# A change to a kernel

A Trainium2 kernel in raw Bass. Each change is traced through the code before it is run; then its result is given, and at the end why.

## The inputs

The reference program's inputs, by name, type and shape:

~~~text
L0_attn_x: float32 [4, 256, 256]
L0_attn_Wq: float32 [256, 256]
L0_attn_Wkv_down: float32 [64, 256]
L0_attn_Wk_up: float32 [256, 64]
L0_attn_Wv_up: float32 [256, 64]
L0_attn_Wo: float32 [256, 256]
L0_ffn_w_fc: float32 [1024, 256]
L0_ffn_w_proj: float32 [256, 1024]
~~~

## The kernel

This version passes the check below. Parts that the changes do not touch are left out, as marked.

~~~python
import concourse.bass as bass
from concourse import mybir
from contextlib import ExitStack
B, T, C, L, H, F = 4, 256, 256, 64, 16, 1024
HD = C // H
P = 128
WINDOW, SINK = 64, 4
TT_ = T // P
CC = C // P
FC = F // P
G = 4
NT = H // G
BLK = 64
VW = HD + 1
QB = 128.0
# ... lines 16 to 23 stand in the diff
    bf16, fp16 = mybir.dt.bfloat16, mybir.dt.float16
    ALU = mybir.AluOpType
# ... lines 26 to 28 left out
    with ctx:
        def sb(name, shape, dt):
            return ctx.enter_context(nc.sbuf_tensor(name, shape, dt))
        def sem(name):
            return ctx.enter_context(nc.semaphore(name))
# ... lines 34 to 37 left out
        mask1 = sb("mask1", [P, T - BLK], bf16)
        msink = sb("msink", [P, H * SINK], bf16)
        bias = sb("bias", [BIAS_ROWS, 2 * H + 1, P], bf16)
        mov = sb("mov", [BIAS_ROWS, T], bf16)
        rowlo = sb("rowlo", [P, 1], fp32)
# ... lines 43 to 49 stand in the diff
        wvu_r = sb("wvu_r", [P, CC, L], fp32)
# ... lines 51 to 78 stand in the diff
        ve1 = sb("ve1", [P, TT_], fp32)
        rs1 = sb("rs1", [P, TT_], fp32)
# ... lines 81 to 86 left out
        gx = sb("gx", [P, TT_], fp32)
        gxr = sb("gxr", [P, TT_], fp32)
# ... lines 89 to 99 stand in the diff
        KL = sb("KL", [P, NT, T], fp16)
        BDH = sb("BDH", [P, NT, P], fp16)
        BDL = sb("BDL", [P, NT, P], fp16)
        VH = sb("VH", [P, 3, H, VW], fp16)
        VL = sb("VL", [P, 3, H, VW], fp16)
        vs32 = sb("vs32", [H * SINK, H, HD], fp32)
# ... lines 106 to 112 left out
        EH = sb("EH", [P, G, NT, T], fp16)
        EL = sb("EL", [P, G, NT, T], fp16)
        ES32 = sb("ES32", [H * SINK, T], fp32)
        ESH = sb("ESH", [H * SINK, T], fp16)
# ... lines 117 to 123 stand in the diff
        gl = sb("gl", [P, TT_, F], fp32)
        sth = sb("sth", [P, TT_, 2, 6], fp32)
# ... lines 126 to 137 left out
        ring = [ctx.enter_context(nc.psum_tensor(f"ring{i}", [P, 2, 512], fp32)) for i in range(3)]
        aux = ctx.enter_context(nc.psum_tensor("aux", [P, 512], fp32))
        acc = ctx.enter_context(nc.psum_tensor("acc", [P, 512], fp32))
        def stage(name, per):
            return sem(name), per, 0
        primed = []
        def primed_stage(name, per):
            primed.append(sem(name))
            return primed[-1], per, 1
        ld_id = sem("ld_id"); ld_const = sem("ld_const"); ld_w = [sem(f"ld_w{n}") for n in ("q", "kv", "ku", "vu", "o")]; ld_wf = sem("ld_wf"); ld_wp = sem("ld_wp")
        ld_x = stage("ld_x", 16); ld_res = stage("ld_res", 16); st_out = primed_stage("st_out", 16)
        memsets = sem("memsets")
# ... lines 150 to 162 stand in the diff
        gx_ok = stage("gx_ok", TT_); tx_ok = stage("tx_ok", TT_); a1_ok = stage("a1_ok", 1)
        pool_f = stage("pool_f", 4)
        s1 = stage("s1", 6); s1s = stage("s1s", 1); red1 = primed_stage("red1", 6); red1s = stage("red1s", 1)
# ... lines 166 to 172 stand in the diff
        xa_ok = primed_stage("xa_ok", TT_); o_ok = primed_stage("o_ok", TT_)
        DF, DB = 9, 11
        dve_f = stage("dve_f", DF); dve_b = stage("dve_b", DB)
        def wait(eng, st, b, k=None):
            s, per, start = st
            v = b * per + (per if k is None else k) + start
            if not isinstance(v, int) or v > start:
                eng.wait_ge(s, v)
        def wait_before(eng, st, b):
            wait(eng, st, b, 0)
# ... lines 183 to 187 left out
        out_v = out.rearrange("b (i p) c -> b p i c", p=P)
        USES = (
# ... lines 190 to 196 stand in the diff
        NU = len(USES)
        assert NU % 3 == 0
        AT = {(n, i): u for u, (n, i, _) in enumerate(USES)}
        def take(eng, name, i, b, back, front):
            u = AT[(name, i)]
# ... lines 202 to 232 left out
        def _(sp):
# ... lines 234 to 237 left out
            for dst, src in ((rowlo, c_rowlo), (gmask, c_gmask), (vsmask, c_vsmask), (idh, c_idh), (VSH, c_vsones),
# ... lines 239 to 241 left out
                sp.dma_start(view, src).then_inc(ld_const, 16)
            def body(b, back, front):
# ... lines 244 to 246 left out
                if back:
                    wait_before(sp, xa_ok, b)
                    sp.dma_start(xres[:], x_v[b]).then_inc(ld_res[0], 16)
# ... lines 250 to 254 left out
        def _(pool):
            for n, (dst, v) in enumerate(((neghalf, -0.5), (wsq, 0.0), (ones, 1.0), (BDH, 0.0), (BDL, 0.0),
                                          (VH, 1.0), (VL, 0.0), (VSL, 0.0))):
                nc.gpsimd.memset(dst[:], v).then_inc(memsets, 1)
            pool.wait_ge(memsets, N_SET)
# ... lines 260 to 268 stand in the diff
                wait(pool, exh, b, r + 1)
                if r == 0:
                    wait_before(pool, pv, b)
                at = (slice(None), slice(2 * gp, 2 * gp + 2), slice(2 * tp, 2 * tp + 2))
                nc.gpsimd.tensor_tensor(EL[at].rearrange("p g t q -> p g (t q)"), E32[:, r % 2],
                                        EH[at].rearrange("p g t q -> p g (t q)"), ALU.subtract).then_inc(el_ok[0], 1)
            def body(b, back, front):
                if front:
                    f = b + 1
                    wait_apart(pool, var1, f)
                    nc.gpsimd.tensor_scalar(ve1[:], mv1[:, :, 1], LN_EPS, None, ALU.add).then_inc(pool_f[0], 1)
                    wait(pool, pool_f, f, 1)
                    nc.gpsimd.tensor_tensor(rs1[:], ve1[:], neghalf[:, 0:TT_], ALU.pow).then_inc(rstd1[0], 1)
# ... lines 282 to 284 left out
                if front:
                    wait_apart(pool, gx_ok, f)
                    nc.gpsimd.tensor_scalar(ve2[:], mv2[:, :, 1], FFN_EPS, None, ALU.add).then_inc(pool_f[0], 1)
                    wait(pool, pool_f, f, 2)
                    nc.gpsimd.tensor_tensor(rs2[:], ve2[:], neghalf[:, 0:TT_], ALU.pow).then_inc(pool_f[0], 1)
                    wait(pool, pool_f, f, 3)
                    nc.gpsimd.tensor_tensor(ga1[:], rs2[:], gx[:], ALU.mult).then_inc(pool_f[0], 1)
# ... lines 292 to 296 left out
                    nc.gpsimd.tensor_scalar(a1[:], ga1[:], gam128[:, 0:1], None, ALU.mult).then_inc(a1_ok[0], 1)
                if back:
# ... lines 299 to 301 left out
                    nc.gpsimd.tensor_tensor(ESL[:], ES32[:], ESH[:], ALU.subtract).then_inc(els[0], 1)
                    for i in range(TT_):
                        wait_apart(pool, gh_ok, b, i + 1)
                        nc.gpsimd.tensor_scalar(veh[:, i:i + 1], mvh[:, i, 1:2], FFN_EPS, None, ALU.add).then_inc(pool_b[0], 1)
                        wait(pool, pool_b, b, 3 * i + 1)
                        nc.gpsimd.tensor_tensor(rsh[:, i:i + 1], veh[:, i:i + 1], neghalf[:, 0:1], ALU.pow).then_inc(pool_b[0], 1)
                        wait(pool, pool_b, b, 3 * i + 2)
                        nc.gpsimd.tensor_tensor(ga2[:, i:i + 1], rsh[:, i:i + 1], gh[:, i:i + 1], ALU.mult).then_inc(pool_b[0], 1)
# ... lines 310 to 312 left out
                        nc.gpsimd.tensor_scalar(a2[:, i:i + 1], ga2[:, i:i + 1], gam128[:, 1:2], None, ALU.mult).then_inc(a2_ok[0], 1)
            schedule(pool, body)
        @block.scalar
        def _(act):
            for n, (dst, src) in enumerate(((wq_r[:], wq.rearrange("(c p) k -> p c k", p=P)), (wkv_r[:], wkv),
                                            (wku_r[:], wku.rearrange("(c p) k -> p c k", p=P)),
# ... lines 319 to 325 stand in the diff
                rows = w.shape[0]
# ... lines 327 to 345 stand in the diff
                    for i in range(TT_):
                        wait(act, fc, b, i + 1)
# ... lines 348 to 350 left out
                        nc.scalar.activation(gl[:, i, :], ring[AT[("fc", i)] % 3][:].rearrange("p a n -> p (a n)"),
                                             ACT.Gelu, scale=a1[:, i:i + 1]).then_inc(gelu[0], 1)
                    for r in range(4):
# ... lines 354 to 358 left out
                        src = ring[AT[("p2", r)] % 3]
# ... lines 360 to 363 left out
                        nc.scalar.activation(E32[:, r % 2], src[:], ACT.Exp, scale=un[:, 0:1]).then_inc(ex[0], 1)
                        nc.scalar.activation(EH[at].rearrange("p g t q -> p g (t q)"), src[:], ACT.Exp, scale=un[:, 0:1]).then_inc(exh[0], 1)
                    wait(act, s2s, b)
                    for e in (ES32, ESH):
                        nc.scalar.activation(e[:], aux[0:H * SINK, 0:T], ACT.Exp, scale=un[0:H * SINK, 0:1]).then_inc(exs[0], 1)
# ... lines 369 to 371 left out
                if front:
                    wait(act, tr_x, f)
# ... lines 374 to 380 stand in the diff
                    if not back:
                        weights()
# ... lines 383 to 391 stand in the diff
                    nc.scalar.activation(qh[:], ring[AT[("f_q", 0)] % 3][:].rearrange("p a n -> p (a n)"), ACT.Copy).then_inc(qh_ok[0], 1)
                    wait(act, mm_k, f)
# ... lines 394 to 400 stand in the diff
                    else:
# ... lines 402 to 408 stand in the diff
                    for i in range(TT_):
                        wait(act, tr_h, b, i + 1)
                        if i == 0:
                            wait_before(act, pr, b)
                        nc.scalar.activation(t2h[:, i].rearrange("p k n -> p (k n)"), ring[AT[("t2T", i)] % 3][:].rearrange("p a n -> p (a n)"),
# ... lines 414 to 420 stand in the diff
                    nc.scalar.activation(tern[:, 1, c * C:(c + 1) * C], wpr_r[:, c // 4, (c % 4) * C:(c % 4 + 1) * C], ACT.Abs,
                                         accum_out=wsum[:, 1, c:c + 1]).then_inc(w_abs, 1)
            def weights_transposed():
                for c in range(CC):
                    act.wait_ge(w_tr, 4 + c)
                    nc.scalar.activation(fcT[:, c, :], ring[1 + c][:, 0, :].bitcast(fp16), ACT.Copy).then_inc(w_ev, 1)
            schedule(act, body)
        @block.vector
        def _(dve):
            def flat(t):
                return t.rearrange("p a n -> p (a n)")
            pro = [0]
            def did_pro(ins):
                pro[0] += 1
                ins.then_inc(dve_pro, 1)
            def settle_pro():
# ... lines 437 to 453 stand in the diff
                                        apply_absolute_value=True).then_inc(w_abs, 1)
            def weights():
                dve.wait_ge(w_tot, 1)
                did_pro(nc.vector.tensor_reduce(out=gam[:], in_=acc[:, 0:2 * FC].rearrange("p (a c) -> p a c", a=2), axis=AX.X, op=ALU.add))
                settle_pro()
                nc.vector.tensor_scalar(gam128[:], gam[:], 1.0 / (F * C * QB), None, ALU.mult).then_inc(means, 1)
# ... lines 460 to 464 left out
            def ternary(n):
# ... lines 466 to 468 left out
                nc.vector.scalar_tensor_tensor(out=tern[:, n], in0=w, scalar=thr[:, n:n + 1], in1=neg_t[:, n],
                                               op0=ALU.is_gt, op1=ALU.subtract).then_inc(w_tern, 1)
            def second_transposed():
                for j, slot in enumerate((acc, aux)):
                    dve.wait_ge(w_tr, 6 + j)
                    nc.vector.tensor_copy(prT[:, 4 * j:4 * j + 4, :], slot[:].bitcast(fp16).rearrange("p (k c) -> p k c", k=4)).then_inc(w_ev, 1)
            def body(b, back, front):
# ... lines 476 to 482 left out
                if back:
                    for r in range(6):
                        wait(dve, s1, b, r + 1)
                        src = ring[AT[("p1", r)] % 3]
# ... lines 487 to 502 left out
                    nc.vector.tensor_scalar(mhl[:, :, 0, :], mm[:], -1.0, None, ALU.mult).then_inc(m_ok[0], 1)
                    wait(dve, m_ok, b, 1)
                    nc.vector.scalar_tensor_tensor(out=mhl[:, :, 1, :], in0=mm[:], scalar=-1.0, in1=mhl[:, :, 0, :],
                                                   op0=ALU.mult, op1=ALU.subtract).then_inc(m_ok[0], 1)
                    wait(dve, mT, b)
                    wait_before(dve, s2s, b)
                    nc.vector.tensor_copy(mov[BLK:BLK + 2 * H, :], aux[BLK:BLK + 2 * H, 0:T // 2].bitcast(bf16)).then_inc(mT_ok[0], 1)
                if front:
# ... lines 511 to 520 left out
                    if back:
                        wait(dve, tr_x, b)
                    for i in range(TT_):
                        nc.vector.tensor_scalar(xn[:, i, :], xin[:, i, :], mv1[:, i, 0:1], rs1[:, i:i + 1],
                                                ALU.subtract, ALU.mult).then_inc(xn_ok[0], 1)
# ... lines 526 to 541 left out
                    did(nc.vector.reciprocal(gxr[:], gx[:]), "f")
                    settle("f")
# ... lines 544 to 549 stand in the diff
                        wait(dve, gelu, b, i + 1)
                        for j in range(2):
                            did(nc.vector.bn_stats(sth[:, i, j, :], gl[:, i, 512 * j:512 * j + 512]), "b")
                        settle("b", wait_apart)
                        did(nc.vector.bn_aggr(mvh[:, i, :], flat(sth[:, i])), "b")
                        settle("b")
                        nc.vector.tensor_scalar(nmh[:, i:i + 1], mvh[:, i, 0:1], -1.0, None, ALU.mult).then_inc(nm_ok[0], 1)
                    for i in range(TT_):
# ... lines 558 to 561 left out
                                                apply_absolute_value=True).then_inc(gh_ok[0], 1)
                        wait(dve, gh_ok, b, i + 1)
                        did(nc.vector.reciprocal(ghr[:, i:i + 1], gh[:, i:i + 1]), "b")
                        settle("b")
                        nc.vector.tensor_scalar(t2s[:, i, :], ch[:, i, :], ghr[:, i:i + 1], QB, ALU.mult, ALU.mult).then_inc(t2[0], 1)
                if back:
                    for i in range(TT_):
                        wait(dve, pv, b, i + 1)
                        o = (acc if i == 0 else aux)[:, 0:H * VW].rearrange("p (h d) -> p h d", h=H)
                        did(nc.vector.reciprocal(rden[:, i, :], o[:, :, HD]), "b")
# ... lines 572 to 585 stand in the diff
                    wait(dve, qh_ok, f)
                    if not back:
                        dve.wait_ge(ld_const, N_CONST)
                        dve.wait_ge(memsets, N_SET)
                    nc.vector.scalar_tensor_tensor(out=flat(Q), in0=qh[:], scalar=rowlo[:, 0:1],
# ... lines 591 to 598 stand in the diff
                        o = bass.AP(o.tensor, o.offset, [o.ap[0], [P + SINK, NT], [NT * SINK, G], [1, SINK]])
# ... lines 600 to 610 stand in the diff
                    nc.vector.tensor_tensor(VSL[:, :, 0:HD], vs32[:], VSH[:, :, 0:HD], ALU.subtract).then_inc(vs_ok[0], 1)
# ... lines 612 to 614 left out
                if back:
                    for i in range(TT_):
# ... lines 617 to 626 stand in the diff
                        wait(dve, pr, b, i + 1)
                        wait(dve, a2_ok, b, i + 1)
                        nc.vector.scalar_tensor_tensor(out=ob[:, i, :], in0=acc[:, i * C:(i + 1) * C], scalar=a2[:, i:i + 1],
                                                       in1=xat[:, i, :], op0=ALU.mult, op1=ALU.add).then_inc(o_ok[0], 1)
                assert not front or steps["f"] == DF, steps
# ... lines 632 to 634 left out
        def _(pe):
            def flat(t):
                return t.rearrange("p a n -> p (a n)")
# ... lines 638 to 642 left out
            last.then_inc(w_tr, 1)
            pe.wait_ge(ld_w[1], 16)
            for c in range(CC):
                nc.tensor.transpose(ring[1][:, 0, c * L:(c + 1) * L], wkv_r[:, c * P:(c + 1) * P], idf[0:L, 0:L])
            for n, w in enumerate((wku_r, wvu_r)):
                pe.wait_ge(ld_w[2 + n], 16)
# ... lines 649 to 662 stand in the diff
                nc.tensor.matmul(acc[:, 0:2 * FC], ones[:], flat(wsum), start=True, stop=True).then_inc(w_tot, 1)
            def weights():
                wait(pe, q_ok, 0)
                wait(pe, kl_ok, 0)
                pe.wait_ge(w_tern, 1)
                for c in range(CC):
# ... lines 669 to 671 left out
                    last.then_inc(w_tr, 1)
                pe.wait_ge(w_tern, 2)
                pe.wait_ge(means, 1)
                wait(pe, vs_ok, 0, 1)
                for j, slot in enumerate((acc, aux)):
# ... lines 677 to 680 left out
                    last.then_inc(w_tr, 1)
                pe.wait_ge(w_ev, N_EV + 4)
                pe.wait_ge(ld_const, N_CONST)
            def body(b, back, front):
                f = b + 1
                def slot(name, i=0):
                    return take(pe, name, i, b, back, front)
                def fc_tile(i):
                    if i == 0:
                        wait(pe, th_ok, b); wait(pe, tl_ok, b)
# ... lines 691 to 696 left out
                if back:
                    wait(pe, q_ok, b); wait(pe, kh_ok, b)
# ... lines 699 to 712 left out
                    wait(pe, vs_ok, b)
# ... lines 714 to 726 left out
                    wait(pe, mT_ok, b); wait(pe, kl_ok, b)
# ... lines 728 to 746 left out
                    nc.tensor.matmul(aux[:, 0:T], bias[:, 2 * H, :], mov[:], start=True, stop=False, skip_group_check=True)
                    for t in range(NT):
                        for K in (BDH, BDL):
                            last = nc.tensor.matmul(aux[:, 0:T], K[:, t, :], Q[:, t, :], start=False,
                                                    stop=(t == NT - 1 and K is BDL), skip_group_check=True)
                    last.then_inc(s2s[0], 1)
# ... lines 753 to 759 stand in the diff
                            nc.tensor.transpose(s[:, 0, c * T + i * P:c * T + (i + 1) * P], xn[:, i, c * P:(c + 1) * P], idf[:])
                    wait(pe, tx_ok, f)
                    for c in range(CC):
# ... lines 763 to 790 stand in the diff
                    wait(pe, exh, b)
# ... lines 792 to 798 stand in the diff
                                             start=(n == 0), stop=False, skip_group_check=True)
                        for h in range(H):
                            t, g = divmod(h, G)
                            parts = ((0, P, 0, 0),) if i == 0 else ((0, BLK, P, 1), (BLK, BLK, P + BLK, 2))
                            for p0, m, q0, v in parts:
# ... lines 804 to 820 stand in the diff
                    for i in range(TT_):
                        wait(pe, t2, b, i + 1)
                        s = slot("t2T", i)
# ... lines 824 to 826 left out
                    wait(pe, y_ok, b)
                    if front:
                        wait(pe, vs_ok, f)
# ... lines 830 to 833 left out
                    for i in range(TT_):
                        wait(pe, t2h_ok, b, i + 1)
                        wait(pe, t2l_ok, b, i + 1)
                        for k in range(FC):
                            for src in (t2h, t2l):
# ... lines 839 to 849 stand in the diff
    import numpy as np
# ... lines 851 to 875 left out
    mov[0:BLK] = np.tile(np.eye(BLK), (1, T // BLK))
# ... lines 877 to 903 left out
~~~

## The check

Each version is built for the chip and then run in the instruction-level simulator with its race detector on. The run must end, and the outputs must be finite and agree with the reference within bounds. A version can fail by a data race, a semaphore race, a deadlock, NaN or inf, wrong values, a read of memory that it has not written, or a refusal by the build. The simulator fills memory that was never written with NaN and refuses most reads of bytes that still belong to an earlier tile. The race detector takes semaphore waits and drains, with what follows from them, as order. Queue order serves between TensorE's matmuls and transposes, except in the row-tile case below; on another engine it does not order a compute instruction's write after an earlier compute instruction's read, whatever the distance. It also counts as data races, when nothing orders them, two engines on one PSUM bank and 32-partition quadrant, reads included; two matmuls from different row tiles of one tiling mode into one bank and quadrant; and two Pool instructions in which different Q7 cores both read or both write the same 16 partitions, the cores being counted from each operand's start partition. A wait on an engine's compute instruction covers its earlier compute instructions. Most reads of SBUF or PSUM bytes last written under another tensor's name are refused, padding included.

## Change 1, to the kernel above

~~~diff
--- before.py
+++ after.py
@@ -16,8 +16,9 @@
 LN_EPS, FFN_EPS = 1e-5, 1e-6
 BIAS_ROWS = BLK + 2 * H + SINK
 MASKED = -(2.0 ** 100)
-TOP = 2.0 ** 14
-LEAST = 2.0 ** -56
+NORM = 2.0 ** 8
+KV_SCALE = 2.0 ** -6
+LEAST = 2.0 ** -32
 def layer_kernel(nc, x, wq, wkv, wku, wvu, wo, wfc, wproj, c_idf, c_idh, c_idb, c_mask0, c_mask1,
                  c_msink, c_bias, c_mov, c_rowlo, c_gmask, c_vsmask, c_vsones, out):
     fp32, fp32r = mybir.dt.float32, mybir.dt.float32r
@@ -43,7 +44,7 @@
         gmask = sb("gmask", [P, G], fp32)
         vsmask = sb("vsmask", [H * SINK, H], fp32)
         ones = sb("ones", [P, P], fp32)
-        neghalf = sb("neghalf", [P, 3], fp32)
+        neghalf = sb("neghalf", [P, 5], fp32)
         wq_r = sb("wq_r", [P, CC, C], fp32)
         wkv_r = sb("wkv_r", [L, C], fp32)
         wku_r = sb("wku_r", [P, CC, L], fp32)
@@ -51,28 +52,28 @@
         wo_r = sb("wo_r", [P, CC, C], fp32)
         wfc_r = sb("wfc_r", [P, FC, C], fp32)
         wpr_r = sb("wpr_r", [P, CC, F], fp32)
-        wqT = sb("wqT", [P, CC, H, 2, HD], fp32)
-        wkvT = sb("wkvT", [P, CC, L], fp32)
-        wkT = sb("wkT", [L, H, 2, HD], fp32)
-        wvT = sb("wvT", [L, C], fp32)
-        woT = sb("woT", [P, CC, C], fp32)
+        wqT = sb("wqT", [P, 2, CC, H, 2, HD], fp16)
+        wkvT = sb("wkvT", [P, 2, CC, L], fp16)
+        wkT = sb("wkT", [L, 2, H, 2, HD], fp16)
+        wvT = sb("wvT", [L, 2, C], fp16)
+        woT = sb("woT", [P, 2, CC, C], fp16)
         neg_t = sb("neg_t", [P, 2, FC * C], fp16)
         tern = sb("tern", [P, 2, FC * C], fp16)
         fcT = sb("fcT", [P, CC, F], fp16)
         prT = sb("prT", [P, FC, C], fp16)
         wsum = sb("wsum", [P, 2, FC], fp32)
-        wsq = sb("wsq", [P, 4, 2], fp32)
-        junk = sb("junk", [P, 4, CC * C], bf16)
-        frob = sb("frob", [P, 4], fp32)
-        uvw = sb("uvw", [P, 3], fp32)
-        ruvw = sb("ruvw", [P, 3], fp32)
-        buvw = sb("buvw", [P, 3], fp32)
-        sc = sb("sc", [P, 3], fp32)
-        un = sb("un", [P, 2], fp32)
         gam = sb("gam", [P, 2], fp32)
         thr = sb("thr", [P, 2], fp32)
         nthr = sb("nthr", [P, 2], fp32)
         gam128 = sb("gam128", [P, 2], fp32)
+        wsq = sb("wsq", [P, 5, 2], fp32)
+        junk = sb("junk", [P, 5, CC * C], bf16)
+        sq = sb("sq", [P, 5], fp32)
+        rsq = sb("rsq", [P, 5], fp32)
+        root = sb("root", [P, 5], fp32)
+        sc = sb("sc", [P, 5], fp32)
+        rr = sb("rr", [P, 2], fp32)
+        un = sb("un", [P, 2], fp32)
         xin = sb("xin", [P, TT_, C], fp32)
         st1 = sb("st1", [P, TT_, 6], fp32)
         mv1 = sb("mv1", [P, TT_, 2], fp32)
@@ -89,11 +90,14 @@
         ga1 = sb("ga1", [P, TT_], fp32)
         a1 = sb("a1", [P, TT_], fp32)
         txs = sb("txs", [P, TT_, C], fp32)
-        xnT = sb("xnT", [P, CC, T], fp32)
+        xhT = sb("xhT", [P, CC, T], fp16)
+        xlT = sb("xlT", [P, CC, T], fp16)
         thT = sb("thT", [P, CC, T], fp16)
         tlT = sb("tlT", [P, CC, T], fp16)
-        latT = sb("latT", [L, T], fp32)
-        latS = sb("latS", [L, H, SINK], fp32)
+        latH = sb("latH", [L, T], fp16)
+        latL = sb("latL", [L, T], fp16)
+        latSH = sb("latSH", [L, H, SINK], fp16)
+        latSL = sb("latSL", [L, H, SINK], fp16)
         qh = sb("qh", [P, NT * T], fp16)
         Q = sb("Q", [P, NT, T], fp16)
         KH = sb("KH", [P, NT, T], fp16)
@@ -117,7 +121,8 @@
         ESL = sb("ESL", [H * SINK, T], fp16)
         rden = sb("rden", [P, TT_, H], fp32)
         y = sb("y", [P, TT_, C], fp32)
-        yT = sb("yT", [P, CC, T], fp32)
+        yhT = sb("yhT", [P, CC, T], fp16)
+        ylT = sb("ylT", [P, CC, T], fp16)
         xres = sb("xres", [P, TT_, C], fp32)
         xat = sb("xat", [P, TT_, C], fp32)
         ob = sb("ob", [P, TT_, C], fp32)
@@ -150,13 +155,13 @@
         N_SET = 8
         N_CONST = 16 * 11
         passed = sem("passed")
-        w_tr = sem("w_tr"); w_ev = sem("w_ev"); w_sq = sem("w_sq"); w_sqtot = sem("w_sqtot"); bounds = sem("bounds"); roots = sem("roots"); scales = sem("scales"); undo = sem("undo"); w_abs = sem("w_abs"); w_tot = sem("w_tot"); w_tern = sem("w_tern")
+        w_tr = sem("w_tr"); w_ev = sem("w_ev"); w_sq = sem("w_sq"); w_lo = sem("w_lo"); w_sqtot = sem("w_sqtot"); bounds = sem("bounds"); roots = sem("roots"); scales = sem("scales"); undo = sem("undo"); w_abs = sem("w_abs"); w_tot = sem("w_tot"); w_tern = sem("w_tern")
         dve_pro = sem("dve_pro"); means = sem("means")
         pool_pro = sem("pool_pro")
         tr_x = stage("tr_x", 1); mm_lat = stage("mm_lat", 1); mm_q = stage("mm_q", 1)
         mm_k = stage("mm_k", 1); mm_v = stage("mm_v", 1); mm_vs = stage("mm_vs", 1)
-        xnT_ok = stage("xnT_ok", 1); th_ok = stage("th_ok", 1); tl_ok = stage("tl_ok", 1)
-        lat_ok = stage("lat_ok", 2); qh_ok = stage("qh_ok", 1); q_ok = stage("q_ok", 1)
+        xh_ok = stage("xh_ok", 1); xl_ok = stage("xl_ok", 1); th_ok = stage("th_ok", 1); tl_ok = stage("tl_ok", 1)
+        lath_ok = stage("lath_ok", 2); latl_ok = stage("latl_ok", 2); qh_ok = stage("qh_ok", 1); q_ok = stage("q_ok", 1)
         kh_ok = stage("kh_ok", 1); kl_ok = stage("kl_ok", 1); bd_ok = stage("bd_ok", 2)
         vh_ok = stage("vh_ok", 1); v_ok = stage("v_ok", 1); vs_ok = stage("vs_ok", 3)
         var1 = stage("var1", TT_); rstd1 = stage("rstd1", 1); xn_ok = stage("xn_ok", TT_)
@@ -166,7 +171,7 @@
         m_ok = stage("m_ok", 2); mT = primed_stage("mT", 1); mT_ok = stage("mT_ok", 1)
         s2 = stage("s2", 4); s2s = primed_stage("s2s", 1); ex = primed_stage("ex", 4); exh = stage("exh", 4); el_ok = primed_stage("el_ok", 4); exs = stage("exs", 2); els = stage("els", 1)
         pv = primed_stage("pv", TT_); y_ok = stage("y_ok", TT_); tr_y = primed_stage("tr_y", 1)
-        yT_ok = stage("yT_ok", 1); mm_wo = primed_stage("mm_wo", 1)
+        yh_ok = stage("yh_ok", 1); yl_ok = stage("yl_ok", 1); mm_wo = primed_stage("mm_wo", 1)
         fc = stage("fc", TT_); gelu = primed_stage("gelu", TT_); nm_ok = stage("nm_ok", TT_); ch_ok = stage("ch_ok", TT_); t2 = primed_stage("t2", TT_); gh_ok = stage("gh_ok", TT_)
         tr_h = stage("tr_h", TT_); t2h_ok = stage("t2h_ok", TT_); t2l_ok = primed_stage("t2l_ok", TT_)
         pr = primed_stage("pr", TT_); a2_ok = primed_stage("a2_ok", TT_); pool_b = stage("pool_b", 6)
@@ -190,7 +195,7 @@
             [("p1", r, [(red1, r + 1)]) for r in range(6)]
             + [("fc", i, [(gelu, i + 1)]) for i in range(TT_)]
             + [("p2", r, [(exh, r + 1)]) for r in range(4)]
-            + [("f_tr", 0, [(xnT_ok, 1), (th_ok, 1), (tl_ok, 1)]), ("f_q", 0, [(q_ok, 1)]),
+            + [("f_tr", 0, [(xl_ok, 1), (tl_ok, 1)]), ("f_q", 0, [(q_ok, 1)]),
                ("f_k", 0, [(kl_ok, 1)]), ("f_v", 0, [(v_ok, 1)])]
             + [("t2T", i, [(t2l_ok, i + 1)]) for i in range(TT_)]
         )
@@ -260,9 +265,9 @@
             for s in primed:
                 pool.sem_inc(s, 1)
             pool.wait_ge(bounds, 1)
-            nc.gpsimd.tensor_tensor(ruvw[:], uvw[:], neghalf[:], ALU.pow).then_inc(pool_pro, 1)
+            nc.gpsimd.tensor_tensor(rsq[:], sq[:], neghalf[:], ALU.pow).then_inc(pool_pro, 1)
             pool.wait_ge(pool_pro, 1)
-            nc.gpsimd.tensor_tensor(buvw[:], uvw[:], ruvw[:], ALU.mult).then_inc(roots, 1)
+            nc.gpsimd.tensor_tensor(root[:], sq[:], rsq[:], ALU.mult).then_inc(roots, 1)
             def low_half(b, r):
                 gp, tp = divmod(r, 2)
                 wait(pool, ex, b, r + 1)
@@ -319,7 +324,7 @@
                                             (wvu_r[:], wvu.rearrange("(c p) k -> p c k", p=P)),
                                             (wo_r[:], wo.rearrange("(c p) k -> p c k", p=P)))):
                 act.dma_start(dst, src).then_inc(ld_w[n], 16)
-            for n, w in enumerate((wq_r, wkv_r, wku_r, wvu_r)):
+            for n, w in enumerate((wq_r, wkv_r, wku_r, wvu_r, wo_r)):
                 act.wait_ge(ld_w[n], 16)
                 if n == 0:
                     act.wait_ge(memsets, N_SET)
@@ -327,19 +332,17 @@
                 flat = w[:].rearrange("p a k -> p (a k)") if len(w.shape) == 3 else w[:]
                 nc.scalar.activation(junk[0:rows, n, 0:flat.shape[1]], flat, ACT.Square, accum_out=wsq[0:rows, n, 0:1]).then_inc(w_sq, 1)
             act.wait_ge(w_tr, 1)
-            act.wait_ge(scales, 2)
+            act.wait_ge(scales, 1)
             for c in range(CC):
-                for d in range(2):
-                    nc.scalar.activation(wqT[:, c, :, d, :], ring[0][:, c, 0:C].rearrange("p (h e) -> p h e", h=H),
-                                         ACT.Copy, scale=sc[:, 0:1]).then_inc(w_ev, 1)
+                nc.scalar.activation(wqT[:, 0, c, :, :, :], ring[0][:, c, 0:C].rearrange("p (h e) -> p h e", h=H).unsqueeze(2).to_broadcast([P, H, 2, HD]),
+                                     ACT.Copy, scale=sc[:, 0:1]).then_inc(w_ev, 1)
             act.wait_ge(w_tr, 2)
-            nc.scalar.activation(wkvT[:], ring[1][:, 0, 0:CC * L].rearrange("p (c l) -> p c l", c=CC), ACT.Copy).then_inc(w_ev, 1)
-            for d in range(2):
-                nc.scalar.activation(wkT[:, :, d, :], ring[1][0:L, 1, 0:C].rearrange("p (h e) -> p h e", h=H),
-                                     ACT.Copy, scale=sc[0:L, 1:2]).then_inc(w_ev, 1)
-            nc.scalar.activation(wvT[:], ring[1][0:L, 1, C:2 * C], ACT.Copy, scale=sc[0:L, 2:3]).then_inc(w_ev, 1)
+            nc.scalar.activation(wkvT[:, 0], ring[1][:, 0, 0:CC * L].rearrange("p (c l) -> p c l", c=CC), ACT.Copy, scale=sc[:, 1:2]).then_inc(w_ev, 1)
+            nc.scalar.activation(wkT[:, 0], ring[1][0:L, 1, 0:C].rearrange("p (h e) -> p h e", h=H).unsqueeze(2).to_broadcast([L, H, 2, HD]),
+                                 ACT.Copy, scale=sc[0:L, 2:3]).then_inc(w_ev, 1)
+            nc.scalar.activation(wvT[:, 0], ring[1][0:L, 1, C:2 * C], ACT.Copy, scale=sc[0:L, 3:4]).then_inc(w_ev, 1)
             act.wait_ge(w_tr, 3)
-            nc.scalar.activation(woT[:], ring[2][:, :, 0:C], ACT.Copy).then_inc(w_ev, 1)
+            nc.scalar.activation(woT[:, 0], ring[2][:, :, 0:C], ACT.Copy, scale=sc[:, 4:5]).then_inc(w_ev, 1)
             def body(b, back, front):
                 f = b + 1
                 if back:
@@ -374,7 +377,7 @@
                     src = ring[AT[("f_tr", 0)] % 3]
                     if back:
                         wait(act, mm_q, b)
-                    nc.scalar.activation(xnT[:], src[:, 0, :].rearrange("p (c t) -> p c t", c=CC), ACT.Copy).then_inc(xnT_ok[0], 1)
+                    nc.scalar.activation(xhT[:], src[:, 0, :].rearrange("p (c t) -> p c t", c=CC), ACT.Copy).then_inc(xh_ok[0], 1)
                     if back:
                         wait(act, fc, b)
                     nc.scalar.activation(thT[:], src[:, 1, :].rearrange("p (c t) -> p c t", c=CC), ACT.Copy).then_inc(th_ok[0], 1)
@@ -383,9 +386,9 @@
                     wait(act, mm_lat, f)
                     if back:
                         wait(act, mm_vs, b)
-                    nc.scalar.activation(latT[:], aux[0:L, 0:T], ACT.Copy).then_inc(lat_ok[0], 1)
-                    nc.scalar.activation(latS[:], aux[0:L, 0:SINK].unsqueeze(1).to_broadcast([L, H, SINK]),
-                                         ACT.Copy).then_inc(lat_ok[0], 1)
+                    nc.scalar.activation(latH[:], aux[0:L, 0:T], ACT.Copy).then_inc(lath_ok[0], 1)
+                    nc.scalar.activation(latSH[:], aux[0:L, 0:SINK].unsqueeze(1).to_broadcast([L, H, SINK]),
+                                         ACT.Copy).then_inc(lath_ok[0], 1)
                     wait(act, mm_q, f)
                     if back:
                         wait(act, q_ok, b)
@@ -394,7 +397,7 @@
                     if back:
                         wait(act, s2s, b)
                     nc.scalar.activation(KH[:].rearrange("p t n -> p (t n)"), ring[AT[("f_k", 0)] % 3][:].rearrange("p a n -> p (a n)"),
-                                         ACT.Copy).then_inc(kh_ok[0], 1)
+                                         ACT.Copy, scale=KV_SCALE).then_inc(kh_ok[0], 1)
                     wait(act, mm_v, f)
                     if back:
                         wait(act, pv, b)
@@ -402,7 +405,7 @@
                         act.wait_ge(memsets, N_SET)
                     slot = ring[AT[("f_v", 0)] % 3]
                     nc.scalar.activation(VH[:, :, :, 0:HD], slot[:].rearrange("p a n -> p (a n)")[:, 0:3 * C]
-                                         .rearrange("p (j h d) -> p j h d", j=3, h=H), ACT.Copy).then_inc(vh_ok[0], 1)
+                                         .rearrange("p (j h d) -> p j h d", j=3, h=H), ACT.Copy, scale=KV_SCALE).then_inc(vh_ok[0], 1)
                     if not back:
                         weights_transposed()
                 if back:
@@ -414,7 +417,7 @@
                                              ACT.Copy).then_inc(t2h_ok[0], 1)
                     wait(act, tr_y, b)
                     wait_before(act, mm_wo, b)
-                    nc.scalar.activation(yT[:], aux[:].rearrange("p (c t) -> p c t", c=CC), ACT.Copy).then_inc(yT_ok[0], 1)
+                    nc.scalar.activation(yhT[:], aux[:].rearrange("p (c t) -> p c t", c=CC), ACT.Copy).then_inc(yh_ok[0], 1)
             def weights():
                 act.wait_ge(ld_wp, 16)
                 for c in range(FC):
@@ -437,17 +440,28 @@
                 dve.wait_ge(dve_pro, pro[0])
             def scale_factors():
                 dve.wait_ge(w_sqtot, 1)
-                did_pro(nc.vector.tensor_copy(frob[:], acc[:, 0:8].rearrange("p (a c) -> p a c", a=4)[:, :, 0]))
+                nc.vector.tensor_scalar(sq[:], acc[:, 0:10].rearrange("p (a c) -> p a c", a=5)[:, :, 0], LEAST, None, ALU.max).then_inc(bounds, 1)
+                dve.wait_ge(roots, 1)
+                nc.vector.tensor_scalar(sc[:], rsq[:], NORM, None, ALU.mult).then_inc(scales, 1)
+                did_pro(nc.vector.tensor_scalar(rr[:, 0:1], root[:, 0:1], root[:, 2:3], 1.0 / (NORM ** 2 * HD ** 0.5), ALU.mult, ALU.mult))
+                did_pro(nc.vector.tensor_scalar(rr[:, 1:2], root[:, 4:5], root[:, 3:4], NORM ** -2, ALU.mult, ALU.mult))
                 settle_pro()
-                did_pro(nc.vector.tensor_scalar(uvw[:, 0:1], frob[:, 0:1], float(C) / HD, LEAST, ALU.mult, ALU.max))
-                did_pro(nc.vector.tensor_scalar(uvw[:, 1:3], frob[:, 2:4], frob[:, 1:2], float(C), ALU.mult, ALU.mult))
-                settle_pro()
-                nc.vector.tensor_scalar(uvw[:, 1:3], uvw[:, 1:3], LEAST, None, ALU.max).then_inc(bounds, 1)
-                dve.wait_ge(roots, 1)
-                nc.vector.tensor_scalar(sc[:, 0:1], ruvw[:, 0:1], TOP / HD ** 0.5, None, ALU.mult).then_inc(scales, 1)
-                nc.vector.tensor_scalar(sc[:, 1:3], ruvw[:, 1:3], TOP, None, ALU.mult).then_inc(scales, 1)
-                nc.vector.tensor_scalar(un[:, 0:1], buvw[:, 0:1], buvw[:, 1:2], TOP ** -2, ALU.mult, ALU.mult).then_inc(undo, 1)
-                nc.vector.tensor_scalar(un[:, 1:2], buvw[:, 2:3], 1.0 / TOP, None, ALU.mult).then_inc(undo, 1)
+                nc.vector.tensor_scalar(un[:], rr[:], root[:, 1:2], 1.0 / (NORM * KV_SCALE), ALU.mult, ALU.mult).then_inc(undo, 1)
+            def weight_low_halves():
+                for n, (ev, dst, src) in enumerate((
+                        (1, wqT[:, :, 0], ring[0][:, 0, 0:C]), (2, wqT[:, :, 1], ring[0][:, 1, 0:C]),
+                        (3, wkvT, ring[1][:, 0, 0:CC * L]), (4, wkT, ring[1][0:L, 1, 0:C]),
+                        (5, wvT, ring[1][0:L, 1, C:2 * C]), (6, woT, ring[2][:, :, 0:C]))):
+                    dve.wait_ge(w_ev, ev)
+                    hi, lo = (dst[:, 0], dst[:, 1])
+                    rows = src.shape[0]
+                    if n in (0, 1, 3):
+                        src = src.rearrange("p (h e) -> p h e", h=H).unsqueeze(2).to_broadcast([rows, H, 2, HD])
+                    elif n == 2:
+                        src = src.rearrange("p (c l) -> p c l", c=CC)
+                    k = (0, 0, 1, 2, 3, 4)[n]
+                    nc.vector.scalar_tensor_tensor(out=lo, in0=src, scalar=sc[0:rows, k:k + 1], in1=hi,
+                                                   op0=ALU.mult, op1=ALU.subtract).then_inc(w_lo, 1)
             def weight_sums():
                 dve.wait_ge(ld_wf, 16)
                 nc.vector.tensor_reduce(out=wsum[:, 0, :], in_=wfc_r[:], axis=AX.X, op=ALU.add,
@@ -544,6 +558,7 @@
                     for i in range(TT_):
                         nc.vector.tensor_scalar(txs[:, i, :], cx[:, i, :], gxr[:, i:i + 1], QB, ALU.mult, ALU.mult).then_inc(tx_ok[0], 1)
                     if not back:
+                        weight_low_halves()
                         weight_sums()
                 if back:
                     for i in range(TT_):
@@ -572,14 +587,19 @@
                         settle("b")
                         if i == 0:
                             wait_before(dve, tr_y, b)
-                        nc.vector.scalar_tensor_tensor(out=y[:, i, :].rearrange("p (h d) -> p h d", h=H), in0=o[:, :, 0:HD], scalar=un[:, 1:2],
-                                                       in1=rden[:, i, :].unsqueeze(2).to_broadcast([P, H, HD]),
-                                                       op0=ALU.mult, op1=ALU.mult).then_inc(y_ok[0], 1)
+                        nc.vector.tensor_tensor(y[:, i, :].rearrange("p (h d) -> p h d", h=H), o[:, :, 0:HD],
+                                                rden[:, i, :].unsqueeze(2).to_broadcast([P, H, HD]), ALU.mult).then_inc(y_ok[0], 1)
                 if front:
                     wait(dve, tr_x, f)
                     src = ring[AT[("f_tr", 0)] % 3]
+                    wait(dve, xh_ok, f)
+                    nc.vector.tensor_tensor(xlT[:], src[:, 0, :].rearrange("p (c t) -> p c t", c=CC), xhT[:], ALU.subtract).then_inc(xl_ok[0], 1)
                     wait(dve, th_ok, f)
                     nc.vector.tensor_tensor(tlT[:], src[:, 1, :].rearrange("p (c t) -> p c t", c=CC), thT[:], ALU.subtract).then_inc(tl_ok[0], 1)
+                    wait(dve, mm_lat, f)
+                    wait(dve, lath_ok, f)
+                    nc.vector.tensor_tensor(latL[:], aux[0:L, 0:T], latH[:], ALU.subtract).then_inc(latl_ok[0], 1)
+                    nc.vector.tensor_tensor(latSL[:], aux[0:L, 0:SINK].unsqueeze(1).to_broadcast([L, H, SINK]), latSH[:], ALU.subtract).then_inc(latl_ok[0], 1)
                     if not back:
                         weights()
                         ternary(0)
@@ -591,8 +611,8 @@
                                                    in1=ring[AT[("f_q", 0)] % 3][:].rearrange("p a n -> p (a n)"),
                                                    op0=ALU.mult, op1=ALU.add).then_inc(q_ok[0], 1)
                     wait(dve, kh_ok, f)
-                    nc.vector.tensor_tensor(flat(KL), ring[AT[("f_k", 0)] % 3][:].rearrange("p a n -> p (a n)"),
-                                            flat(KH), ALU.subtract).then_inc(kl_ok[0], 1)
+                    nc.vector.scalar_tensor_tensor(out=flat(KL), in0=ring[AT[("f_k", 0)] % 3][:].rearrange("p a n -> p (a n)"), scalar=KV_SCALE,
+                                                   in1=flat(KH), op0=ALU.mult, op1=ALU.subtract).then_inc(kl_ok[0], 1)
                     wait(dve, kl_ok, f)
                     for d, s in ((BDH, KH), (BDL, KL)):
                         o = flat(d).rearrange("p (t n) -> p t n", t=NT)
@@ -600,11 +620,12 @@
                         nc.vector.tensor_tensor(o, s[:, :, 0:SINK].unsqueeze(2).to_broadcast([P, NT, G, SINK]),
                                                 gmask[:].unsqueeze(1).unsqueeze(3).to_broadcast([P, NT, G, SINK]), ALU.mult).then_inc(bd_ok[0], 1)
                     wait(dve, vh_ok, f)
-                    nc.vector.tensor_tensor(VL[:, :, :, 0:HD], ring[AT[("f_v", 0)] % 3][:].rearrange("p a n -> p (a n)")[:, 0:3 * C]
-                                            .rearrange("p (j h d) -> p j h d", j=3, h=H), VH[:, :, :, 0:HD], ALU.subtract).then_inc(v_ok[0], 1)
+                    nc.vector.scalar_tensor_tensor(out=VL[:, :, :, 0:HD], in0=ring[AT[("f_v", 0)] % 3][:].rearrange("p a n -> p (a n)")[:, 0:3 * C]
+                                                   .rearrange("p (j h d) -> p j h d", j=3, h=H), scalar=KV_SCALE, in1=VH[:, :, :, 0:HD],
+                                                   op0=ALU.mult, op1=ALU.subtract).then_inc(v_ok[0], 1)
                     wait(dve, mm_vs, f)
-                    nc.vector.tensor_tensor(vs32[:], aux[0:H * SINK, 0:C].rearrange("p (h d) -> p h d", h=H),
-                                            vsmask[:].unsqueeze(2).to_broadcast([H * SINK, H, HD]), ALU.mult).then_inc(vs_ok[0], 1)
+                    nc.vector.scalar_tensor_tensor(out=vs32[:], in0=aux[0:H * SINK, 0:C].rearrange("p (h d) -> p h d", h=H), scalar=KV_SCALE,
+                                                   in1=vsmask[:].unsqueeze(2).to_broadcast([H * SINK, H, HD]), op0=ALU.mult, op1=ALU.mult).then_inc(vs_ok[0], 1)
                     wait(dve, vs_ok, f, 1)
                     nc.vector.tensor_copy(VSH[:, :, 0:HD], vs32[:]).then_inc(vs_ok[0], 1)
                     wait(dve, vs_ok, f, 2)
@@ -617,10 +638,14 @@
                         wait(dve, t2h_ok, b, i + 1)
                         nc.vector.tensor_tensor(t2l[:, i].rearrange("p k n -> p (k n)"), ring[AT[("t2T", i)] % 3][:].rearrange("p a n -> p (a n)"),
                                                 t2h[:, i].rearrange("p k n -> p (k n)"), ALU.subtract).then_inc(t2l_ok[0], 1)
+                    wait(dve, yh_ok, b)
+                    wait_before(dve, mm_wo, b)
+                    nc.vector.tensor_tensor(ylT[:], aux[:].rearrange("p (c t) -> p c t", c=CC), yhT[:], ALU.subtract).then_inc(yl_ok[0], 1)
                     wait(dve, mm_wo, b)
                     wait(dve, ld_res, b)
                     for i in range(TT_):
-                        nc.vector.tensor_tensor(xat[:, i, :], aux[:, i * C:(i + 1) * C], xres[:, i, :], ALU.add).then_inc(xa_ok[0], 1)
+                        nc.vector.scalar_tensor_tensor(out=xat[:, i, :], in0=aux[:, i * C:(i + 1) * C], scalar=un[:, 1:2],
+                                                       in1=xres[:, i, :], op0=ALU.mult, op1=ALU.add).then_inc(xa_ok[0], 1)
                     wait(dve, xa_ok, b)
                     wait_before(dve, st_out, b)
                     for i in range(TT_):
@@ -649,14 +674,15 @@
                 for r in range(CC):
                     last = nc.tensor.transpose(ring[1][0:L, 1, n * C + r * P:n * C + (r + 1) * P], w[:, r, :], idf[:])
             last.then_inc(w_tr, 1)
-            pe.wait_ge(w_sq, 4)
-            nc.tensor.matmul(acc[:, 0:8], ones[:], flat(wsq), start=True, stop=True).then_inc(w_sqtot, 1)
             pe.wait_ge(ld_w[4], 16)
             for c in range(CC):
                 for r in range(CC):
                     last = nc.tensor.transpose(ring[2][:, c, r * P:(r + 1) * P], wo_r[:, r, c * P:(c + 1) * P], idf[:])
             last.then_inc(w_tr, 1)
-            N_EV = 4 + 1 + 2 + 1 + 1
+            pe.wait_ge(w_sq, 5)
+            nc.tensor.matmul(acc[:, 0:10], ones[:], flat(wsq), start=True, stop=True).then_inc(w_sqtot, 1)
+            N_EV = 6
+            HALVES = ((0, 0), (0, 1), (1, 0))
             def weight_totals():
                 pe.wait_ge(w_abs, 1 + FC)
                 pe.wait_ge(bounds, 1)
@@ -753,7 +779,7 @@
                 if front:
                     s = slot("f_tr")
                     if not back:
-                        pe.wait_ge(w_ev, N_EV)
+                        pe.wait_ge(w_lo, N_EV)
                     wait(pe, xn_ok, f)
                     for c in range(CC):
                         for i in range(TT_):
@@ -763,28 +789,30 @@
                         for i in range(TT_):
                             last = nc.tensor.transpose(s[:, 1, c * T + i * P:c * T + (i + 1) * P], txs[:, i, c * P:(c + 1) * P], idf[:])
                     last.then_inc(tr_x[0], 1)
+                def q_products():
+                    s = slot("f_q")
+                    for t in range(NT):
+                        for n, (x_half, w_half) in enumerate(HALVES):
+                            for c in range(CC):
+                                last = nc.tensor.matmul(s[:, t // 2, (t % 2) * T:(t % 2 + 1) * T],
+                                                        wqT[:, w_half, c, G * t:G * t + G].rearrange("p h d e -> p (h d e)"), (xhT, xlT)[x_half][:, c, :],
+                                                        start=(n == 0 and c == 0), stop=(n == 2 and c == CC - 1), skip_group_check=True)
+                                if (t, n, c) != (NT - 1, 2, CC - 1):
+                                    yield
+                    last.then_inc(mm_q[0], 1)
                 if front:
-                    wait(pe, xnT_ok, f)
+                    wait(pe, xh_ok, f)
+                    wait(pe, xl_ok, f)
                     if back:
                         wait(pe, exs, b)
-                    for c in range(CC):
-                        last = nc.tensor.matmul(aux[0:L, 0:T], wkvT[:, c, :], xnT[:, c, :], start=(c == 0), stop=(c == CC - 1))
+                    for n, (x_half, w_half) in enumerate(HALVES):
+                        for c in range(CC):
+                            last = nc.tensor.matmul(aux[0:L, 0:T], wkvT[:, w_half, c, :], (xhT, xlT)[x_half][:, c, :],
+                                                    start=(n == 0 and c == 0), stop=(n == 2 and c == CC - 1))
                     last.then_inc(mm_lat[0], 1)
                     if not back:
                         weight_totals()
-                    s = slot("f_q")
-                    for t in range(NT):
-                        for c in range(CC):
-                            last = nc.tensor.matmul(s[:, t // 2, (t % 2) * T:(t % 2 + 1) * T],
-                                                    wqT[:, c, G * t:G * t + G].rearrange("p h d e -> p (h d e)"), xnT[:, c, :],
-                                                    start=(c == 0), stop=(c == CC - 1), skip_group_check=True)
-                    last.then_inc(mm_q[0], 1)
-                    wait(pe, lat_ok, f)
-                    s = slot("f_k")
-                    for t in range(NT):
-                        last = nc.tensor.matmul(s[:, t // 2, (t % 2) * T:(t % 2 + 1) * T],
-                                                wkT[:, G * t:G * t + G].rearrange("p h d e -> p (h d e)"), latT[:], start=True, stop=True)
-                    last.then_inc(mm_k[0], 1)
+                q_steps = q_products() if front else iter(())
                 if back:
                     wait(pe, exs, b)
                     wait(pe, els, b)
@@ -792,7 +820,7 @@
                     wait(pe, el_ok, b)
                     wait_before(pe, o_ok, b)
                     if front:
-                        wait(pe, lat_ok, f)
+                        wait(pe, latl_ok, f)
                     for i, o in ((0, acc), (1, aux)):
                         for n, (e, v) in enumerate(((ESH, VSH), (ESH, VSL), (ESL, VSH))):
                             nc.tensor.matmul(o[:, 0:H * VW], e[:, i * P:(i + 1) * P], v[:].rearrange("p h d -> p (h d)"),
@@ -804,17 +832,35 @@
                                 for e, w in ((EH, VH), (EH, VL), (EL, VH)):
                                     last = nc.tensor.matmul(o[p0:p0 + m, h * VW:(h + 1) * VW], e[:, g, t, q0:q0 + m], w[:, v, h, :],
                                                             start=False, stop=True, skip_group_check=True)
+                            if h % 2:
+                                next(q_steps, None)
+                                if i == 1 or h % 4 == 3:
+                                    next(q_steps, None)
                         last.then_inc(pv[0], 1)
+                for _ in q_steps:
+                    pass
                 if front:
+                    wait(pe, lath_ok, f)
+                    wait(pe, latl_ok, f)
+                    s = slot("f_k")
+                    for t in range(NT):
+                        for n, (l_half, w_half) in enumerate(HALVES):
+                            last = nc.tensor.matmul(s[:, t // 2, (t % 2) * T:(t % 2 + 1) * T],
+                                                    wkT[:, w_half, G * t:G * t + G].rearrange("p h d e -> p (h d e)"), (latH, latL)[l_half][:],
+                                                    start=(n == 0), stop=(n == 2), skip_group_check=True)
+                    last.then_inc(mm_k[0], 1)
                     if back:
                         wait(pe, y_ok, b)
                     s = slot("f_v")
                     for j in range(3):
-                        last = nc.tensor.matmul(s[:, j // 2, (j % 2) * C:(j % 2 + 1) * C], latT[:, BLK * j:BLK * j + P],
-                                                wvT[:], start=True, stop=True)
+                        for n, (l_half, w_half) in enumerate(HALVES):
+                            last = nc.tensor.matmul(s[:, j // 2, (j % 2) * C:(j % 2 + 1) * C], (latH, latL)[l_half][:, BLK * j:BLK * j + P],
+                                                    wvT[:, w_half], start=(n == 0), stop=(n == 2), skip_group_check=True)
                     last.then_inc(mm_v[0], 1)
-                    nc.tensor.matmul(aux[0:H * SINK, 0:C], latS[:].rearrange("p h s -> p (h s)"), wvT[:],
-                                     start=True, stop=True).then_inc(mm_vs[0], 1)
+                    for n, (l_half, w_half) in enumerate(HALVES):
+                        last = nc.tensor.matmul(aux[0:H * SINK, 0:C], (latSH, latSL)[l_half][:].rearrange("p h s -> p (h s)"), wvT[:, w_half],
+                                                start=(n == 0), stop=(n == 2))
+                    last.then_inc(mm_vs[0], 1)
                 if not back:
                     weights()
                 if back:
@@ -839,11 +885,13 @@
                                 last = nc.tensor.matmul(acc[:, i * C:(i + 1) * C], src[:, i, k, :], prT[:, k, :],
                                                         start=(k == 0 and src is t2h), stop=(k == FC - 1 and src is t2l), skip_group_check=True)
                         last.then_inc(pr[0], 1)
-                    wait(pe, yT_ok, b)
-                    for i in range(TT_):
-                        for c in range(CC):
-                            last = nc.tensor.matmul(aux[:, i * C:(i + 1) * C], yT[:, c, i * P:(i + 1) * P], woT[:, c, :],
-                                                    start=(c == 0), stop=(c == CC - 1), skip_group_check=True)
+                    wait(pe, yh_ok, b)
+                    wait(pe, yl_ok, b)
+                    for i in range(TT_):
+                        for n, (y_half, w_half) in enumerate(HALVES):
+                            for c in range(CC):
+                                last = nc.tensor.matmul(aux[:, i * C:(i + 1) * C], (yhT, ylT)[y_half][:, c, i * P:(i + 1) * P], woT[:, w_half, c, :],
+                                                        start=(n == 0 and c == 0), stop=(n == 2 and c == CC - 1), skip_group_check=True)
                     last.then_inc(mm_wo[0], 1)
             schedule(pe, body)
 def shape_constants():
~~~

### Trace

**Step 1. The hunks in order.**
- Constants: `TOP` goes; `NORM` = 2^8, `KV_SCALE` = 2^-6 and `LEAST` = 2^-32 come in.
- `neghalf` becomes [P,5]. The weights become fp16 with a half index. `wsq`, `junk`, `sq`, `rsq`, `root` and `sc` get five columns, and `rr` and `un` two.
- `xhT/xlT`, `latH/latL`, `latSH/latSL` and `yhT/ylT` replace the fp32 tensors.
- Semaphores: `w_lo`, `xh_ok`, `xl_ok`, `lath_ok` (2), `latl_ok` (2), `yh_ok` and `yl_ok` are added. The `f_tr` release becomes `xl_ok`, `tl_ok`.
- Pool: `rsq` and `root` on five columns.
- ACT: five squares, a wait for `scales` 1, and six high-half evacuations counted in `w_ev`. The body uses new names and `KV_SCALE`.
- DVE: new `scale_factors`, new `weight_low_halves` reading ring[0..2], `xlT`/`latL`/`latSL` in the front part, `ylT` and a scaled `xat` in the back part.
- PE: `w_sqtot` moves after the wo transposes, `N_EV` = 6, and f_tr waits for `w_lo`. Products run in three halves. f_q is interleaved into the pv loop, and f_k moves after pv.

**Step 2. Operands of the norms.** `wsq` is memset whole, and Pool's eight memsets match `N_SET` = 8. The second column and the rows of `wkv` above 64 therefore hold zeros. The matmul writes `acc[:, 0:10]`, and DVE reads columns 0, 2, 4, 6 and 8. `neghalf[:]` has five written columns, matching `sq[:]`. All of these bytes are written before they are read.

**Step 3. Prologue cycle?** ACT waits for `w_tr` ≥ 1 and `scales` ≥ 1. `scales` needs `roots`, which needs `bounds`, then `w_sqtot`, then `w_sq` ≥ 5. ACT issues all five squares before it waits for `scales`. PE's wo transposes wait only for a DMA. The call line of `scale_factors` is left out. Nothing printed in this chain runs backwards.

**Step 4. `w_ev` values.** ACT counts: wqT c=0 gives 1, wqT c=1 gives 2, wkvT 3, wkT 4, wvT 5 and woT 6. fcT adds two and prT two, giving `N_EV + 4` = 10, the value PE waits for. The thresholds 1 to 6 in `weight_low_halves` name the right producers. `sc` is ready too, since each `w_ev` count follows ACT's wait for `scales`.

**Step 5. Do the low-half reads meet ACT's reads in a bank?** A ring tensor [P,2,512] fp32 spans two 2 KiB banks, with the middle index naming the bank.
- n=0: DVE reads ring[0] bank 0 after count 1, while ACT may read ring[0] bank 1. These are apart.
- n=1: DVE reads ring[0] bank 1 after count 2, while ACT is in ring[1] bank 0. Apart.
- n=2: DVE reads ring[1] bank 0 after count 3, while ACT reads `ring[1][0:L, 1, 0:C]` in bank 1. Apart.
- n=3: DVE waits for `w_ev` ≥ 4 and reads `ring[1][0:L, 1, 0:C]`. ACT's next instruction is `nc.scalar.activation(wvT[:, 0], ring[1][0:L, 1, C:2 * C], ...)`, the one that makes count 5. Columns 0–255 and 256–511 are bytes 0–1023 and 1024–2047 of one 2 KiB bank. Partitions 0–63 are quadrants 0 and 1 in both.

The Trainium skill's PSUM page says two readers on one bank and quadrant collide even at disjoint columns, ScalarE with VectorE included.

**Step 6. Does anything order that pair?** ACT's wvT follows wkT with no wait between them, and its earlier waits are `w_tr` 2 and `scales` 1. Neither depends on the DVE low-half read. On the DVE side, threshold 4 covers wkT only. Threshold 5 is waited for after the wkT low half has been issued.

Could an earlier DVE wait imply count 5? The printed front chain goes through Pool (`rstd1`) and DVE's own counts. ACT's first printed front work, after woT, waits for `tr_x`, which PE gives only after `w_lo` ≥ 6. No printed DVE wait before n=3 rests on wvT. Some DVE front lines are left out. On the printed lines the pair is unordered in the prologue.

**Step 7. n=4 and n=5.** After count 5 ACT reads ring[2], while DVE reads ring[1] bank 1. After count 6 the woT read is done. Both close.

**Step 8. Activation splits in the steady state.** `xlT` follows `xh_ok` and reads bank 0 while ACT may read bank 1 for `thT`. `tlT` waits for `th_ok`. `latL` waits for `lath_ok` with both counts. `ylT` waits for `yh_ok`. Dropping `xh_ok` and `th_ok` from the releases is covered, because DVE waited for each before incrementing `xl_ok` and `tl_ok`.

**Step 9. Can PE reach pv in a body with both halves?** Take b=0, f=1. PE does `wait(pe, xl_ok, f)`, value 2, before `mm_lat` and therefore before any pv product. DVE gave `xl_ok` = 1 in the first front-only body. In this body DVE first runs `wait(dve, pv, b, i + 1)`. pv is primed with 1, so for i=0 the value is 0·2 + 1 + 1 = 2, and PE must increment it. Only after the y loop does DVE reach `xlT`.

PE waits for DVE's `xlT`, and DVE waits for PE's pv. Previously PE's lat product needed ACT's `xnT_ok` and no low half from DVE. `latl_ok`, which PE also waits for before pv, sits behind the same DVE loop. This is a cycle on every schedule.

**Step 10. Remaining places.** `q_products` has 4·3·2 = 24 matmuls and 23 yields. The pv loop asks 12 times for i=0 and 16 times for i=1, which exhausts the generator, and the final drain also handles the front-only body. The scales cancel: `un[0]` undoes NORM^3·KV_SCALE for K together with NORM for Q, with 1/sqrt(HD) kept. `un[1]` undoes V and wo.

**Step 11. Ranking.** Two faults stand. The bank conflict on ring[1] bank 1 lies in the weight prologue, before the first output batch. The PE–DVE cycle comes at the first body holding both back and front, well after it. A detector that works from semaphore order should meet the unordered pair first. If races were reported only for runs that end, the hang would be named instead. The forecast is a data race, with a deadlock close behind.

Verdict before the run: it fails with a data race (chance of passing: 2 in 100).

### Result

The version was refused by the build.

~~~text
AssertionError: scalar_tensor_tensor: in0 lowers to [[1024, 128], [16, 16], [0, 2], [1, 16]], which has 3 free dimensions of more than one element; the compiler back end takes at most two besides the partition dimension (contiguous dimensions merge: slice or rearrange the operand so that they do, or issue one scalar_tensor_tensor per outer index) (the compiler back end: "ScalarTensorTensor instruction requires 2D or 3D inputs")
  line 658, in _: schedule(dve, body)
  line 232, in schedule: body(-1, False, True)
  line 561, in body: weight_low_halves()
  line 463, in weight_low_halves: nc.vector.scalar_tensor_tensor(out=lo, in0=src, scalar=sc[0:rows, k:k + 1], in1=hi,
~~~

## Trying a fix

The message refuses `in0` of the `scalar_tensor_tensor` in `weight_low_halves`: three free dimensions, at most two allowed. For n = 0, `ring[0][:, 0, 0:C]` becomes H = 16 heads at step 16, two copies at step 0, and HD = 16 elements at step 1. Step 0 prevents merging. The change's broadcast also serves n = 1 and 3. One instruction per copy leaves two dimensions in `lo` and `hi`; incrementing `w_lo` after the last copy keeps PE's count 6. The other new `scalar_tensor_tensor` operands merge to at most two. Two faults behind the refusal are mended too: step 5's bank pair, by threshold 5 for `wkT`, and step 9's PE-DVE cycle, by moving DVE's `xlT` to `latSL` ahead of its pv wait, where all their producers are reachable.

~~~diff
--- before.py
+++ after.py
@@ -451,16 +451,20 @@
                 for n, (ev, dst, src) in enumerate((
                         (1, wqT[:, :, 0], ring[0][:, 0, 0:C]), (2, wqT[:, :, 1], ring[0][:, 1, 0:C]),
-                        (3, wkvT, ring[1][:, 0, 0:CC * L]), (4, wkT, ring[1][0:L, 1, 0:C]),
+                        (3, wkvT, ring[1][:, 0, 0:CC * L]), (5, wkT, ring[1][0:L, 1, 0:C]),
                         (5, wvT, ring[1][0:L, 1, C:2 * C]), (6, woT, ring[2][:, :, 0:C]))):
                     dve.wait_ge(w_ev, ev)
                     hi, lo = (dst[:, 0], dst[:, 1])
                     rows = src.shape[0]
+                    parts = None
                     if n in (0, 1, 3):
-                        src = src.rearrange("p (h e) -> p h e", h=H).unsqueeze(2).to_broadcast([rows, H, 2, HD])
+                        src = src.rearrange("p (h e) -> p h e", h=H)
+                        parts = [(lo[:, :, d], hi[:, :, d]) for d in range(2)]
                     elif n == 2:
                         src = src.rearrange("p (c l) -> p c l", c=CC)
                     k = (0, 0, 1, 2, 3, 4)[n]
-                    nc.vector.scalar_tensor_tensor(out=lo, in0=src, scalar=sc[0:rows, k:k + 1], in1=hi,
-                                                   op0=ALU.mult, op1=ALU.subtract).then_inc(w_lo, 1)
+                    for lo_d, hi_d in parts or [(lo, hi)]:
+                        last = nc.vector.scalar_tensor_tensor(out=lo_d, in0=src, scalar=sc[0:rows, k:k + 1], in1=hi_d,
+                                                              op0=ALU.mult, op1=ALU.subtract)
+                    last.then_inc(w_lo, 1)
             def weight_sums():
                 dve.wait_ge(ld_wf, 16)
@@ -580,14 +584,4 @@
                         settle("b")
                         nc.vector.tensor_scalar(t2s[:, i, :], ch[:, i, :], ghr[:, i:i + 1], QB, ALU.mult, ALU.mult).then_inc(t2[0], 1)
-                if back:
-                    for i in range(TT_):
-                        wait(dve, pv, b, i + 1)
-                        o = (acc if i == 0 else aux)[:, 0:H * VW].rearrange("p (h d) -> p h d", h=H)
-                        did(nc.vector.reciprocal(rden[:, i, :], o[:, :, HD]), "b")
-                        settle("b")
-                        if i == 0:
-                            wait_before(dve, tr_y, b)
-                        nc.vector.tensor_tensor(y[:, i, :].rearrange("p (h d) -> p h d", h=H), o[:, :, 0:HD],
-                                                rden[:, i, :].unsqueeze(2).to_broadcast([P, H, HD]), ALU.mult).then_inc(y_ok[0], 1)
                 if front:
                     wait(dve, tr_x, f)
@@ -601,4 +595,15 @@
                     nc.vector.tensor_tensor(latL[:], aux[0:L, 0:T], latH[:], ALU.subtract).then_inc(latl_ok[0], 1)
                     nc.vector.tensor_tensor(latSL[:], aux[0:L, 0:SINK].unsqueeze(1).to_broadcast([L, H, SINK]), latSH[:], ALU.subtract).then_inc(latl_ok[0], 1)
+                if back:
+                    for i in range(TT_):
+                        wait(dve, pv, b, i + 1)
+                        o = (acc if i == 0 else aux)[:, 0:H * VW].rearrange("p (h d) -> p h d", h=H)
+                        did(nc.vector.reciprocal(rden[:, i, :], o[:, :, HD]), "b")
+                        settle("b")
+                        if i == 0:
+                            wait_before(dve, tr_y, b)
+                        nc.vector.tensor_tensor(y[:, i, :].rearrange("p (h d) -> p h d", h=H), o[:, :, 0:HD],
+                                                rden[:, i, :].unsqueeze(2).to_broadcast([P, H, HD]), ALU.mult).then_inc(y_ok[0], 1)
+                if front:
                     if not back:
                         weights()
~~~

Each copy now has two free dimensions at most, and the increment after the last one covers both, so `w_lo` still reaches 6. Threshold 5 keeps ScalarE out of ring[1] bank 1. PE gets `xl_ok` and `latl_ok` before DVE waits for pv. The moved block needs only transposes and ScalarE copies that likely precede pv, but left-out lines carry part of that order, and the numeric bounds have never been exercised. Chance of passing: 66 in 100.

The patched version passed the check.

The pass confirms that the patched version builds, ends and meets the bounds; no run tested a hunk alone, and it was not run on a chip. The patch cures the fault for the check. `wkT`'s low half gives up its overlap with `wvT`'s copy. The forecast's "needs only transposes and ScalarE copies" is wrong: `wait(dve, mm_lat, f)` needs PE's product too. Its "likely" rests on left-out lines.

## Why change 1 failed

The rule is the build's, as its message states it: a `scalar_tensor_tensor` operand must merge to at most two free dimensions. Before the change no DVE instruction made the two copies of a head: ACT wrote each with its own `activation` in `for d in range(2)`, and the printed broadcast in a `scalar_tensor_tensor`, that of `rden`, had only two.

On a chip. The build refuses this version, so no program exists and nothing reaches a chip.

The trace in hindsight. Steps 4 to 7 examined `weight_low_halves` for counts and banks, not for the shape of `in0`. Its steps and counts can be written out from the printed lines; that they are one dimension too many takes knowledge of the instruction's limit.

The conflict of steps 5 and 6 and the cycle of step 9 follow from the printed lines, the first as far as those go. No run showed either, since the patched version mends both along with the refusal. Both would come after the build, so step 11, which counted two faults and forecast a data race, missed the refusal that comes first.

Step 10 miscounts the scales: `NORM` cubed already includes Q's factor, so "together with NORM for Q" counts it twice.

To carry over. When a change adds a `scalar_tensor_tensor` or alters an operand of one, write out each operand's [step, count] pairs and merge the contiguous ones; at most two free dimensions of more than one element may remain. A broadcast's zero step between two other such dimensions leaves three. Do this before tracing races or waits.
